# A change to a kernel

A Trainium2 kernel in raw Bass. Each change is traced through the code before it is run; then its result is given, and at the end why.

## The inputs

From the reference program:

~~~python
kernel_name = 'mk_perceiver_d2_seqx_r4_04de15'
~~~

The reference program's inputs, by name, type and shape:

~~~text
x: float32 [1, 256, 512]
ctx_2048: float32 [1, 4096, 512]
L0_xattn_ln_w: float32 [512]
L0_xattn_ln_b: float32 [512]
L0_xattn_wq: float32 [2048, 512]
L0_xattn_wq_scale: float32 []
L0_xattn_q_in_scale: float32 [512]
L0_xattn_wqx: float32 [2048, 512]
L0_xattn_wqx_scale: float32 []
L0_xattn_qx_in_scale: float32 [512]
L0_xattn_wk: float32 [1024, 512]
L0_xattn_wk_scale: float32 []
L0_xattn_k_in_scale: float32 [512]
L0_xattn_wv: float32 [1024, 512]
L0_xattn_wv_scale: float32 []
L0_xattn_v_in_scale: float32 [512]
L0_xattn_w_kv_x: float32 [2048, 512]
L0_xattn_qln_w: float32 [128]
L0_xattn_qln_b: float32 [128]
L0_xattn_kln_w: float32 [128]
L0_xattn_kln_b: float32 [128]
L0_xattn_qxln_w: float32 [128]
L0_xattn_qxln_b: float32 [128]
L0_xattn_kxln_w: float32 [128]
L0_xattn_kxln_b: float32 [128]
L0_xattn_wproj: float32 [512, 4096]
L0_xattn_proj_w_scale: float32 []
L0_xattn_proj_in_scale: float32 []
L0_xattn_proj_smooth: float32 [4096]
L0_attn_W_Q: float32 [16, 128, 512]
L0_attn_W_K: float32 [16, 128, 512]
L0_attn_W_V: float32 [16, 128, 512]
L0_attn_W_O: float32 [16, 512, 128]
L0_ffn_gate_w: float32 [2048, 512]
L0_ffn_up_w: float32 [2048, 512]
L0_ffn_down_w: float32 [512, 2048]
L1_xattn_Wq: float32 [512, 512]
L1_xattn_bq: float32 [512]
L1_xattn_Wkv: float32 [512, 1024]
L1_xattn_bkv: float32 [1024]
L1_xattn_Wp: float32 [512, 512]
L1_xattn_bp: float32 [512]
L1_attn_wq: float32 [2048, 512]
L1_attn_wk: float32 [512, 512]
L1_attn_wv: float32 [512, 512]
L1_attn_wo: float32 [512, 2048]
L1_ffn_gate_w: float32 [32, 512]
L1_ffn_w_gate_up: float32 [32, 512, 704]
L1_ffn_w_down: float32 [32, 352, 512]
L1_ffn_ws_gate_up: float32 [512, 1408]
L1_ffn_ws_down: float32 [704, 512]
~~~

## The kernel

This version passes the check below. Parts that the changes do not touch are left out, as marked.

~~~python
from contextlib import ExitStack
import concourse.bass as bass
import numpy as np
from concourse import mybir
F32 = mybir.dt.float32
BF16 = mybir.dt.bfloat16
U8 = mybir.dt.uint8
U16 = mybir.dt.uint16
U32 = mybir.dt.uint32
ALU = mybir.AluOpType
ACT = mybir.ActivationFunctionType
AX = mybir.AxisListType
P = 128
TOK = 256
NT = TOK // P
DM = 512
KC = DM // P
D = 128
SC = 4096
NCT = SC // P
NH = 16
# ... lines 22 to 43 left out
    def sb(self, name, shape, dt=F32):
        return self.memory.enter_context(self.nc.sbuf_tensor(f"{self.name}_{name}", shape, dt))
    def ps(self, name, shape, dt=F32):
        return self.memory.enter_context(self.nc.psum_tensor(f"{self.name}_{name}", shape, dt))
# ... lines 48 to 55 left out
class Chain:
    def __init__(self, eng, sem, base=0):
        self.eng, self.sem, self.base, self.n = eng, sem, base, 0
    def after(self, ins):
        self.n += 1
        ins.then_inc(self.sem, 1)
# ... lines 62 to 71 left out
def layernorm_stage(nc, name, C, x, xT, xn=None, second=None):
# ... lines 73 to 119 left out
def fp8_inputs_stage(nc, C, lnT, vec, quantised):
    with Stage(nc, "quant") as st:
        inv = st.sb("inv", [P, 4, KC])
# ... lines 123 to 141 left out
def fp8_projections_stage(nc, C, quantised, W, vecs, scales, qT, qxT, kT, v):
    HC = 4
    kinds = [
        (0, W["wq"], 4, (0, 1), qT), (1, W["wqx"], 4, (4, 5), qxT), (2, W["wk"], 2, (2, 3), kT), (3, W["wv"], 2, None, v)]
    with Stage(nc, "proj") as st:
# ... lines 147 to 159 left out
        first = [sum(k[2] for k in kinds[:i]) for i in range(4)]
        with nc.Block() as block:
            @block.sync
            def _(sp):
                for i, (_, src, n, _, _) in enumerate(kinds):
                    with sp.Fori(0, n // 2) as c:
                        for u in range(2):
                            sp.wait_ge(s_mm, c * 4 + 2 * (first[i] + u + 1))
# ... lines 168 to 170 left out
            def _(pe):
                pe.sem_inc(s_mm, 4)
                pe.sem_inc(s_tp, 2)
                for i, (k, _, n, ln, _) in enumerate(kinds):
                    with pe.Fori(0, n // 2) as c:
                        def project(u, t):
                            if t == 0:
                                pe.wait_ge(s_w[u], (c + first[i] // 2 + 1) * 16)
                            pe.wait_ge(s_mmf, c * 4 + (2 * first[i] + 2 * u + t + 1))
# ... lines 180 to 183 left out
                        def turn(u, t):
                            s = 2 * first[i] + 2 * u + t
                            pe.wait_ge(s_norm, c * 4 + (s + 3))
                            pe.wait_ge(s_tpf, c * 4 + (s + 1))
                            for h in range(HC):
                                mm = pe.transpose(tp[t][:, h, :], norm[t][:, h, :], C["ident"][:, :])
                            mm.then_inc(s_tp, 1)
# ... lines 191 to 198 left out
            def _(act):
                act.sem_inc(s_mmf, 2)
                for i, (k, _, n, ln, dst) in enumerate(kinds):
                    with act.Fori(0, n // 2) as c:
                        for u in range(2):
                            for t in range(NT):
                                s = 2 * first[i] + 2 * u + t
                                act.wait_ge(s_mm, c * 4 + (s + 5))
                                if ln is None:
                                    act.activation(dst[:, t, bass.ds(c * 1024 + u * 512, 512)],
                                                   mmp[t][:, :, :].rearrange("p a b -> p (a b)"), ACT.Copy,
                                                   scale=scales[:, k:k + 1]).then_inc(s_mmf, 1)
                                    continue
                                act.wait_ge(s_norm, c * 4 + (s + 1))
                                act.activation(raw[t][:, :, :], mmp[t][:, :, :], ACT.Copy,
                                               scale=scales[:, k:k + 1]).then_inc(s_mmf, 1)
# ... lines 215 to 217 left out
            def _(dve):
# ... lines 219 to 221 left out
                for i, (k, _, n, ln, dst) in enumerate(kinds):
                    if ln is None:
                        continue
                    with dve.Fori(0, n // 2) as c:
                        chain = Chain(dve, s_dve, c * PER + first[i] // 2 * PER)
                        link = chain.after
                        def normalise(u, t):
                            s = 2 * first[i] + 2 * u + t
                            dve.wait_ge(s_mmf, c * 4 + (s + 3))
                            for h in range(HC):
                                ins = dve.bn_stats(stats[:, h, :], raw[t][:, h, :])
                            chain.settle(ins)
                            for h in range(HC):
                                ins = dve.bn_aggr(mv[:, h, :], stats[:, h, :])
                            link(ins)
# ... lines 237 to 240 left out
                            for h in range(HC):
                                ins = dve.tensor_scalar(norm[t][:, h, :], raw[t][:, h, :], mv[:, h, 0:1], rstd[:, h:h + 1],
                                                        ALU.subtract, ALU.mult)
                            ins.then_inc(s_norm, 1)
                        def put(u, t):
                            s = 2 * first[i] + 2 * u + t
                            dve.wait_ge(s_tp, c * 4 + (s + 3))
                            dve.tensor_scalar(dst[:, bass.ds(c * 8 + u * 4, 4), t * P:(t + 1) * P], tp[t][:, :, :],
                                              vecs[:, ln[0]:ln[0] + 1], vecs[:, ln[1]:ln[1] + 1],
                                              ALU.mult, ALU.add).then_inc(s_tpf, 1)
                        steps = [(0, 0), (0, 1), (1, 0), (1, 1)]
                        for j, (u, t) in enumerate(steps):
                            normalise(u, t)
                            if j:
                                put(*steps[j - 1])
                        put(*steps[3])
                        assert chain.n == PER, chain.n
def self_attention_stage(nc, C, qT, kT, v, inv_smooth, cat):
    scale = D**-0.5
    with Stage(nc, "self") as st:
# ... lines 261 to 264 left out
        probT = [st.sb(f"probT{u}", [P, NT, TOK]) for u in range(2)]
        peak = st.sb("peak", [P, 2, NT])
        shift = st.sb("shift", [P, 2, NT])
        total = st.sb("total", [P, 2, NT])
        inv = st.sb("inv", [P, 2, NT])
        sp_ = [st.ps(f"scores{u}", [P, NT, TOK]) for u in range(2)]
        tp = [st.ps(f"tp{u}", [P, NT, TOK]) for u in range(2)]
        scaled = st.sb("scaled_out", [P, 2, TOK])
        op = st.ps("out", [P, 2, TOK])
        names = "staged scores shift exp norm turned probT out put dve"
        s_in, s_sc, s_sh, s_exp, s_norm, s_tp, s_pt, s_out, s_put, s_dve = (st.sem(n) for n in names.split())
        with nc.Block() as block:
            @block.gpsimd
            def _(pool):
                with pool.Fori(0, NG) as g:
                    pool.wait_ge(s_out, g * 2)
                    pool.tensor_copy(q[:, :, :], qT[:, bass.ds(g * 2, 2), :]).then_inc(s_in, 1)
                    pool.tensor_copy(k[:, :], kT[:, bass.ds(g, 1), :].rearrange("p a n -> p (a n)")).then_inc(s_in, 1)
                    pool.tensor_copy(val[:, :, :], v[:, :, bass.ds(g * D, D)]).then_inc(s_in, 1)
            @block.tensor
            def _(pe):
                with pe.Fori(0, NG) as g:
                    pe.wait_ge(s_in, g * 3 + 3)
                    pe.wait_ge(s_exp, g * 4)
# ... lines 289 to 292 left out
                    for u in range(2):
                        pe.wait_ge(s_norm, g * 2 + u + 1)
                        pe.wait_ge(s_pt, g * 2)
                        for t in range(NT):
                            for kt in range(NT):
                                mm = pe.transpose(tp[u][:, kt, t * P:(t + 1) * P], prob[u][:, t, kt * P:(kt + 1) * P],
                                                  C["ident"][:, :])
                        mm.then_inc(s_tp, 1)
                    pe.wait_ge(s_put, g)
                    for u in range(2):
                        pe.wait_ge(s_pt, g * 2 + u + 1)
                        for kt in range(NT):
                            mm = pe.matmul(op[:, u, :], val[:, kt, :], probT[u][:, kt, :], start=(kt == 0), stop=(kt == 1))
                        mm.then_inc(s_out, 1)
            @block.scalar
            def _(act):
                with act.Fori(0, NG) as g:
                    act.wait_ge(s_tp, g * 2)
                    act.wait_ge(s_norm, g * 2)
                    for u in range(2):
                        act.wait_ge(s_sh, g * 2 + u + 1)
                        for t in range(NT):
                            act.activation(prob[u][:, t, :], sp_[u][:, t, :], ACT.Exp, bias=shift[:, u, t:t + 1],
                                           scale=scale, accum_out=total[:, u, t:t + 1]).then_inc(s_exp, 1)
                    for u in range(2):
                        act.wait_ge(s_tp, g * 2 + u + 1)
                        act.wait_ge(s_out, g * 2)
                        act.copy(probT[u][:, :, :], tp[u][:, :, :]).then_inc(s_pt, 1)
            @block.vector
            def _(dve):
                PER = 8
                with dve.Fori(0, NG) as g:
                    chain = Chain(dve, s_dve, g * PER)
                    link = chain.after
                    for u in range(2):
                        dve.wait_ge(s_sc, g * 2 + u + 1)
                        link(dve.tensor_reduce(peak[:, u, :], sp_[u][:, :, :], AX.X, ALU.max))
                        dve.tensor_scalar(shift[:, u, :], peak[:, u, :], -scale, None, ALU.mult).then_inc(s_sh, 1)
                    for u in range(2):
                        dve.wait_ge(s_exp, g * 4 + 2 * u + 2)
                        link(dve.reciprocal(inv[:, u, :], total[:, u, :]))
                        link(dve.tensor_scalar(prob[u][:, 0, :], prob[u][:, 0, :], inv[:, u, 0:1], None, ALU.mult))
                        dve.tensor_scalar(prob[u][:, 1, :], prob[u][:, 1, :], inv[:, u, 1:2], None, ALU.mult) \
                           .then_inc(s_norm, 1)
                    dve.wait_ge(s_out, g * 2 + 2)
                    link(dve.tensor_tensor(scaled[:, :, :], op[:, :, :], inv_smooth[:, bass.ds(g * 2, 2)].unsqueeze(2)
                                           .to_broadcast([P, 2, TOK]), ALU.mult))
                    link(dve.tensor_scalar(cat[:, bass.ds(g * 2, 2), :], scaled[:, :, :], FP8_MAX, -FP8_MAX,
                                           ALU.min, ALU.max))
                    dve.sem_inc(s_put, 1)
                    assert chain.n == PER, chain.n
def wide_cross_attention_stage(nc, C, ctxT, wkv_dram, qxT, vecs, inv_smooth, cat):
    scale = D**-0.5
    QT = 8
    NQ = NCT // QT
    NS = SC // 512
# ... lines 349 to 367 stand in the diff
        inv = st.sb("inv", [P, 4])
        invrow = st.sb("invrow", [P, 2, TOK])
# ... lines 370 to 383 stand in the diff
                with sp.Fori(0, NG // 2) as i:
                    for e in range(2):
                        sp.wait_ge(s_a, i * (2 * A) + (e * A + NB))
                        sp.dma_start(w[e][:, :, :], wkv_dram[bass.ds(i * 2 + e, 1)].rearrange("a p k n -> (a p) k n")) \
                          .then_inc(s_w[e], 16)
            @block.gpsimd
# ... lines 390 to 396 stand in the diff
                        body(i, e)
            @block.tensor
            def _(pe):
                pe.sem_inc(s_a, 2 * A)
                def group(i, e):
                    def at(per, n):
                        return i * (2 * per) + (e * per + n)
                    def a_free(n):
                        pe.wait_ge(s_ac, at(A, n + 1))
                    def products(c):
                        for n in range(4 * c, 4 * c + 4):
                            a_free(n)
                            for j in range(2):
                                for kc in range(KC):
                                    t = 2 * n + j
                                    mm = pe.matmul(a[n % 4][:, j * 256:(j + 1) * 256], ctxT[:, kc, t * P:(t + 1) * P],
                                                   w[e][:, kc, :], start=(kc == 0), stop=(kc == KC - 1))
                            mm.then_inc(s_a, 1)
                    def turn_keys(c):
                        pe.wait_ge(s_kn, at(NQ, c + 1))
                        for m in range(2 * c, 2 * c + 2):
                            pe.wait_ge(s_bc, at(B, m + 1))
# ... lines 419 to 459 stand in the diff
                    for c in range(NQ):
# ... lines 461 to 475 stand in the diff
            def _(act):
                act.sem_inc(s_ac, 4)
                act.sem_inc(s_bc, 2)
                def group(i, e):
                    def at(per, n):
                        return i * (2 * per) + (e * per + n)
                    def keep_products(c):
                        for n in range(4 * c, 4 * c + 4):
                            act.wait_ge(s_a, at(A, 2 * A + n + 1))
                            both = a[n % 4][:, :].rearrange("p (j x) -> p j x", j=2)
                            act.copy(values[:, 2 * n:2 * n + 2, :], both[:, :, D:])
                            act.copy(keys[:, 2 * n:2 * n + 2, :], both[:, :, :D]).then_inc(s_ac, 1)
                    def keep_keys(c):
                        for m in range(2 * c, 2 * c + 2):
                            act.wait_ge(s_b, at(B, m + 1))
                            act.activation(keysT[:, m * 512:(m + 1) * 512], b[m % 2][:, :], ACT.Identity,
                                           bias=vecs[:, 7:8], scale=vecs[:, 6:7]).then_inc(s_bc, 1)
# ... lines 493 to 514 stand in the diff
                PER = 4 * 4 + 4 * 2 + 2 * 4
                def group(i, e):
                    def at(per, n):
                        return i * (2 * per) + (e * per + n)
                    chain = Chain(dve, s_dve, at(PER, 0))
                    link = chain.after
                    def normalise(c):
                        for j in range(QT):
                            if j % 2 == 0:
                                dve.wait_ge(s_ac, at(A, 4 + 4 * c + j // 2 + 1))
                            ins = dve.bn_stats(stats[:, j, :], keys[:, QT * c + j, :])
                        chain.settle(ins)
                        for j in range(QT):
                            ins = dve.bn_aggr(mv[:, j, :], stats[:, j, :])
                        link(ins)
                        dve.tensor_scalar(veps[:, :], mv[:, :, 1], EPS, None, ALU.add).then_inc(s_var, 1)
                        dve.wait_ge(s_std, at(NQ, c + 1))
                        link(dve.reciprocal(rstd[:, :], std[:, :]))
                        for j in range(QT):
# ... lines 534 to 560 stand in the diff
                        link(dve.tensor_scalar(cat[:, bass.ds(i * 4 + (NH + 2 * e + h), 1), :].rearrange("p a n -> p (a n)"),
                                               scaled[:, :], FP8_MAX, -FP8_MAX, ALU.min, ALU.max))
# ... lines 563 to 574 stand in the diff
def fp8_output_stage(nc, C, cat, w_dram, wscale, x):
    CH = 4
    with Stage(nc, "oproj") as st:
        power = st.sb("power", [P, CH * TOK], BF16)
        shifted = st.sb("shifted", [P, CH * TOK])
        lhs = st.sb("lhs", [P, 2 * NH, TOK])
        w = [st.sb(f"w{i}", [P, 4, DM]) for i in range(2)]
        acc = [st.ps(f"acc{t}", [P, DM]) for t in range(NT)]
        s_w = [st.sem(f"w_loaded{i}") for i in range(2)]
        s_q, s_mm, s_dve = (st.sem(n) for n in ("rounded", "products", "dve"))
        NCH = 2 * NH // CH
        with nc.Block() as block:
            @block.sync
            def _(sp):
                for c in range(NCH):
                    if c >= 2:
                        sp.wait_ge(s_mm, c - 1)
                    sp.dma_start(w[c % 2][:, :, :], w_dram[c]).then_inc(s_w[c % 2], 16)
            @block.vector
            def _(dve):
                link = Chain(dve, s_dve).after
                for c in range(NCH):
                    part = cat[:, CH * c:CH * (c + 1), :].rearrange("p a b -> p (a b)")
                    fp8_round(dve, link, part, power[:, :], shifted[:, :],
                              lhs[:, CH * c:CH * (c + 1), :].rearrange("p a b -> p (a b)"))
# ... lines 600 to 614 left out
def causal_attention_stage(nc, C, xT, A, x):
    scale = D**-0.5
    NP = NH // 2
    with Stage(nc, "causal") as st:
# ... lines 619 to 624 left out
        probT = [st.sb(f"probT{u}", [P, NT, TOK]) for u in range(2)]
# ... lines 626 to 628 left out
        peak = st.sb("peak", [P, 2, NT])
        shift = st.sb("shift", [P, 2, NT])
        total = st.sb("total", [P, 2, NT])
        inv = st.sb("inv", [P, 2, NT])
        pp = [st.ps(f"proj{i}", [P, 2, TOK]) for i in range(2)]
        sc = [st.ps(f"scores{u}", [P, NT, TOK]) for u in range(2)]
# ... lines 635 to 638 left out
        names = "wfree const masks proj proj_copied scores masked shift exp norm turned probT out z acc dve"
        (s_wf, s_c, s_mk, s_p, s_pc, s_sc, s_ms, s_sh, s_exp, s_norm, s_tp, s_pt, s_out, s_z, s_acc, s_dve) = (
            st.sem(n) for n in names.split())
        with nc.Block() as block:
            @block.sync
            def _(sp):
                with sp.Fori(0, NP // 2) as i:
                    for e in range(2):
                        sp.wait_ge(s_acc, i * 2 + (e + 1))
                        sp.dma_start(wqkv[e][:, :, :, :], A["wqkv0"][bass.ds(i * 2 + e, 1)].rearrange("a p j k n -> (a p) j k n")) \
                          .then_inc(s_w[e], 16)
                        sp.dma_start(wo[e][:, :, :], A["wo0"][bass.ds(i * 2 + e, 1)].rearrange("a p u n -> (a p) u n")) \
# ... lines 651 to 660 left out
            def _(pe):
                pe.sem_inc(s_acc, 2)
                pe.wait_ge(s_mk, 1)
                for t in range(NT):
                    pe.matmul(acc[t][:, :], C["ident"][:, :], zeros[:, :], start=True, stop=False,
                              skip_group_check=True)
                with pe.Fori(0, NP // 2) as i:
                    for e in range(2):
# ... lines 669 to 687 left out
                        for u in range(2):
# ... lines 689 to 691 left out
                            for t in range(NT):
                                for kt in range(NT):
# ... lines 694 to 702 left out
                        mm.then_inc(s_out, 1)
# ... lines 704 to 710 left out
            def _(act):
                act.sem_inc(s_pc, 2)
                with act.Fori(0, NP // 2) as i:
                    for e in range(2):
                        for j, dst in enumerate((q[:, :, :], k[:, :, :], v[:, :, :, :].rearrange("p t u d -> p t (u d)"))):
                            act.wait_ge(s_p, i * 6 + (3 * e + j + 1))
                            act.copy(dst, pp[(3 * e + j) % 2][:, :, :]).then_inc(s_pc, 1)
                        for u in range(2):
                            n = 2 * e + u
                            act.wait_ge(s_sh, i * 4 + (n + 1))
                            for t in range(NT):
                                act.activation(masked[u][:, t, :], masked[u][:, t, :], ACT.Exp, bias=shift[:, u, t:t + 1],
                                               accum_out=total[:, u, t:t + 1]).then_inc(s_exp, 1)
                        for u in range(2):
                            act.wait_ge(s_tp, i * 4 + (2 * e + u + 1))
                            act.copy(probT[u][:, :, :], tp[:, :, :]).then_inc(s_pt, 1)
            @block.vector
            def _(dve):
                PER = 6
                dve.wait_ge(s_mk, 3)
                with dve.Fori(0, NP // 2) as i:
                    for e in range(2):
                        chain = Chain(dve, s_dve, i * (2 * PER) + e * PER)
                        link = chain.after
                        for u in range(2):
# ... lines 736 to 742 left out
                            dve.tensor_scalar(shift[:, u, :], peak[:, u, :], -1.0, None, ALU.mult).then_inc(s_sh, 1)
                        for u in range(2):
                            dve.wait_ge(s_exp, i * 8 + (4 * e + 2 * u + 2))
# ... lines 746 to 749 left out
                        dve.wait_ge(s_out, i * 2 + (e + 1))
# ... lines 751 to 756 left out
def mx_dequantise(dve, link, src, stat, power, shifted, out):
    NB = DM // 32
# ... lines 759 to 819 left out
def ffn_stage(nc, C, xn, weights, x):
    NF = 4
    with Stage(nc, "ffn") as st:
# ... lines 823 to 837 left out
        with nc.Block() as block:
            @block.vector
            def _(dve):
# ... lines 841 to 843 left out
                for n, (f, t) in enumerate(steps):
# ... lines 845 to 849 left out
                    ins = dve.tensor_tensor(h[b][:, :], h[b][:, :], up[b][:, :], ALU.mult)
                    ins.then_inc(s_u, 1)
# ... lines 852 to 858 left out
            def _(act):
                for t in range(NT):
                    act.wait_ge(s_t, t + 1)
                    act.copy(xT[:, :, t * P:(t + 1) * P], tp[t][:, :].rearrange("p (k n) -> p k n", n=P)).then_inc(s_c, 1)
                def keep(n):
                    act.wait_ge(s_t, n + 3)
                    act.copy(hT[:, n, :, :].rearrange("p a b -> p (a b)"), tp[n % 2][:, :]).then_inc(s_c, 1)
                for n, (f, t) in enumerate(steps):
# ... lines 867 to 869 left out
                    act.activation(e_neg[n % 2][:, :], gate[n % 2][:, :], ACT.Exp, scale=-1.0).then_inc(s_e, 1)
# ... lines 871 to 874 left out
            def _(pe):
                def turn(n):
                    pe.wait_ge(s_q, n + 1)
                    if n >= 2:
                        pe.wait_ge(s_c, n - 1)
                    for j in range(4):
                        mm = pe.transpose(tp[n % 2][:, j * P:(j + 1) * P], deq[n % 2][:, j * P:(j + 1) * P], C["ident"][:, :])
                    mm.then_inc(s_t, 1)
# ... lines 883 to 940 left out
def int8_queries_stage(nc, C, A, xT, qrows, qscale):
    HD = 32
    with Stage(nc, "xq") as st:
        w = st.sb("w", [P, KC, DM])
        bias = st.sb("bias", [P, DM])
# ... lines 946 to 950 left out
        s_in, s_mm, s_q, s_t, s_dve = (st.sem(n) for n in ("loaded", "products", "rounded", "turned", "dve"))
        with nc.Block() as block:
            @block.sync
            def _(sp):
                sp.dma_start(w[:, :, :], A["x_wq"]).then_inc(s_in, 16)
                sp.dma_start(bias[:, :], A["x_bq"]).then_inc(s_in, 16)
            @block.tensor
            def _(pe):
                pe.wait_ge(s_in, 32)
# ... lines 960 to 971 left out
            def _(dve):
                link = Chain(dve, s_dve).after
                dve.wait_ge(s_in, 32)
# ... lines 975 to 999 left out
def int8_cross_attention_stage(nc, C, A, ctxT, qrows, qscale, outT):
    HD, HC, CC = 32, 4, 4
    NS = SC // 512
    LN255 = float(np.log(255.0))
    with Stage(nc, "int8") as st:
# ... lines 1005 to 1010 left out
        values = st.sb("values", [P, NCT, P], BF16)
# ... lines 1012 to 1019 left out
        NPT = 4
        probT = [st.sb(f"probT{i}", [P, 2 * TOK, 2], BF16) for i in range(NPT)]
        peaks = [st.sb(f"peaks{i}", [P, NS]) for i in range(2)]
        peak = st.sb("peak", [P, 1])
        shift = st.sb("shift", [P, 2 * HC])
        totals = st.sb("totals", [P, 2 * HC, NS])
        total = st.sb("total", [P, 2 * HC])
# ... lines 1027 to 1061 left out
        (s_in, s_a, s_aa, s_ad, s_b, s_ba, s_bd, s_vq, s_kf, s_kp, s_pk, s_exp, s_sc, s_row,
         s_out, s_put, s_vt, s_dve, s_pool, s_free, s_hi) = (st.sem(n) for n in names.split())
        def exponentials(h):
            return ring_a.reader(use_a["second", 2 * h + 1, NS - 1])[1]
        NA, NB_ = len(ring_a.readers), len(ring_b.readers)
        with nc.Block() as block:
            @block.sync
            def _(sp):
                with sp.Fori(0, CC) as c:
                    sp.wait_ge(s_free, c * 3)
                    sp.dma_start(w[:, :, :], A["x_wkv"][bass.ds(c, 1)].rearrange("a p k n -> (a p) k n")).then_inc(s_w, 16)
                    sp.dma_start(kbias[:, :], A["x_bk"][bass.ds(c, 1)].rearrange("a p n -> (a p) n")).then_inc(s_w, 16)
                    sp.dma_start(vbias[:, :], A["x_bv"][bass.ds(c, 1)].rearrange("a p n -> (a p) n")).then_inc(s_w, 16)
            @block.gpsimd
            def _(pool):
                with pool.Fori(0, CC) as c:
                    pool.wait_ge(s_put, c)
                    pool.tensor_copy(q[:, :, :], qrows[:, bass.ds(c * HC, HC), :]).then_inc(s_in, 1)
                    pool.tensor_copy(qs[:, :, :], qscale[:, :, bass.ds(c * HC, HC)]).then_inc(s_in, 1)
                    chain = Chain(pool, s_pool, c * (4 * NS))
                    for n in range(NS):
                        pool.wait_ge(s_kf, c * NS + n + 1)
                        pool.wait_ge(s_b, c * NB_ + (0 if n < 2 else 4 + 2 * (n - 1)))
# ... lines 1085 to 1093 left out
            def _(pe):
                with pe.Fori(0, CC) as c:
                    def a_free(n):
                        who = ring_a.before(n)
                        if who is None:
                            pe.wait_ge(s_put, c)
                        elif who[0] == "act":
                            pe.wait_ge(s_aa, c * ring_a.count("act") + who[1])
                        else:
                            pe.wait_ge(s_ad, c * ring_a.count("dve") + who[1])
                    def b_free(n):
                        who = ring_b.before(n)
                        if who is None:
                            pe.wait_ge(s_put, c)
# ... lines 1108 to 1112 left out
                    for n in range(NS):
# ... lines 1114 to 1117 left out
                        mm.then_inc(s_a, 1)
# ... lines 1119 to 1150 left out
                    for step in order:
# ... lines 1152 to 1158 left out
                        elif what == "turn":
# ... lines 1160 to 1163 left out
                            for k in range(2):
                                for t in range(NT):
                                    kt = 2 * j + k
# ... lines 1167 to 1300 left out
        bias = st.sb("bias", [P, DM])
        acc = [st.ps(f"acc{t}", [P, DM]) for t in range(NT)]
        s_in, s_mm, s_dve = (st.sem(n) for n in ("loaded", "products", "dve"))
# ... lines 1304 to 1325 left out
        def sb(name, shape, dt=F32):
            return memory.enter_context(nc.sbuf_tensor(name, shape, dt))
# ... lines 1328 to 1421 left out
                    def scores(h):
                        pe.wait_ge(s_rd, g * NX + h + 2)
                        if h >= 1:
                            pe.wait_ge(s_v, g * 2 + 2)
                        pe.wait_ge(s_sd, g * HG + max(h - 1, 0))
                        for jt in range(NT):
                            mm = pe.matmul(psc[h % 2][:, jt, :], keyT[:, jt * P:(jt + 1) * P], query[h % 2][:, :],
                                           start=True, stop=True)
                        mm.then_inc(s_s, 1)
                    def weigh(h):
                        pe.wait_ge(s_v, g * 2 + 2)
                        pe.wait_ge(s_sd, g * HG + h + 1)
                        pe.wait_ge(s_z, g * HG + h)
                        for jt in range(NT):
                            mm = pe.matmul(po[:, :], val[:, jt, :], sc[h % 2][:, jt, :], start=(jt == 0), stop=(jt == NT - 1))
                        mm.then_inc(s_o, 1)
# ... lines 1438 to 1475 left out
                    def put(h):
                        act.wait_ge(s_o, g * HG + h + 1)
                        act.wait_ge(s_acc, g * HG + max(h - 1, 0))
                        act.copy(z[h % 2][:, :], po[:, :]).then_inc(s_z, 1)
# ... lines 1480 to 1530 left out
        earlier = st.sb("earlier", [P, 2, P])
        before = st.sb("before", [P, NE, NE])
# ... lines 1533 to 1539 left out
        peak = st.sb("peak", [P, 1])
        total = st.sb("total", [P, 1])
        inv = st.sb("inv", [P, 1])
# ... lines 1543 to 1549 left out
        (s_in, s_mm, s_top, s_sh, s_e, s_pos, s_cf, s_t, s_st, s_sp, s_dve) = (st.sem(n) for n in names.split())
# ... lines 1551 to 1700 left out
        py = st.ps("py", [CAP, DM])
# ... lines 1702 to 1705 left out
        (s_c, s_pick, s_g, s_xb, s_gu, s_e, s_h, s_dn, s_y, s_put, s_ret, s_dve) = (st.sem(n) for n in names.split())
# ... lines 1707 to 1824 left out
                def put(n, b):
                    dve.wait_ge(s_ret, n(-1 + CREDIT))
                    dve.scalar_tensor_tensor(out=puts[b][:, :], in0=slot_rows[:, bass.ds(n(0), 1), :].rearrange("p a n -> p (a n)"),
                                             scalar=lane[:, 0:1],
                                             in1=coef_rows[:, bass.ds(n(0), 1), :].rearrange("p a n -> p (a n)"),
                                             op0=ALU.is_equal, op1=ALU.mult).then_inc(s_put, 1)
# ... lines 1831 to 1868 left out
    A = {}
# ... lines 1870 to 1886 left out
        A[k] = turned(x[n + k], 512)
# ... lines 1888 to 1916 left out
    C = {}
    inv_freq = 1.0 / 10000.0 ** (np.arange(0, D, 2, dtype=np.float32) / np.float32(D))
    freq = np.arange(TOK, dtype=np.float32)[:, None] * inv_freq[None, :].astype(np.float32)
    turn = np.concatenate([freq, freq], 1).T
    C["rope"] = np.stack([np.cos(turn), np.sin(turn)], 1).astype(np.float32)
    perm = np.zeros((P, P), np.float32)
    half = np.arange(P // 2)
# ... lines 1924 to 1936 left out
def build(nc, A, out, stop=99, start=0):
    with ExitStack() as memory:
        def sb(name, shape, dt=F32):
            return memory.enter_context(nc.sbuf_tensor(name, shape, dt))
        x = sb("x_res", [P, NT, DM])
        ident = sb("ident", [P, P])
        ident16 = sb("ident16", [P, P], BF16)
        C = {"ident": ident, "ident16": ident16}
# ... lines 1945 to 1973 left out
        def sb(name, shape, dt=F32):
            return memory.enter_context(nc.sbuf_tensor(name, shape, dt))
# ... lines 1976 to 1983 left out
        qxT = sb("qxT", [P, NH, TOK])
# ... lines 1985 to 2028 left out
    A = {k: nc.dram_tensor(f"hbm_{k}", v.shape, mybir.dt.from_np(v.dtype), kind="ExternalInput").ap()
         for k, v in arrays.items()}
# ... lines 2031 to 2034 left out
~~~

## The check

Each version is built for the chip and then run in the instruction-level simulator with its race detector on. The run must end, and the outputs must be finite and agree with the reference within bounds. A version can fail by a data race, a semaphore race, a deadlock, NaN or inf, wrong values, a read of memory that it has not written, or a refusal by the build. The simulator fills memory that was never written with NaN and refuses most reads of bytes that still belong to an earlier tile.

## Change 1, to the kernel above

~~~diff
--- before.py
+++ after.py
@@ -349,19 +349,19 @@
     NB = NCT // 2
     with Stage(nc, "wide") as st:
         w = [st.sb(f"w{i}", [P, KC, 2 * D]) for i in range(2)]
-        q = [st.sb(f"q{i}", [P, 2, TOK]) for i in range(1)]
+        q = st.sb("q", [P, 2, TOK])
         keysT = st.sb("keysT", [P, SC])
         values = st.sb("values", [P, NCT, D])
         s = [st.sb(f"s{i}", [P, SC]) for i in range(3)]
         keys = s[2][:, :].rearrange("p (n d) -> p n d", d=D)
         NPT = 4
-        probT = [st.sb(f"probT{i}", [P, 2, TOK]) for i in range(NPT)]
+        probT = [st.sb(f"probT{i}", [P, 4, P]) for i in range(NPT)]
         stats = st.sb("stats", [P, QT, 6])
         mv = st.sb("mv", [P, QT, 2])
         veps = st.sb("veps", [P, QT])
         std = st.sb("std", [P, QT])
         rstd = st.sb("rstd", [P, QT])
-        peaks = st.sb("peaks", [P, NS // 2])
+        peaks = st.sb("peaks", [P, NS])
         peak = st.sb("peak", [P, 1])
         shift = st.sb("shift", [P, 4])
         total = st.sb("total", [P, 4])
@@ -370,14 +370,15 @@
         scaled = st.sb("scaled", [P, TOK])
         a = [st.ps(f"a{i}", [P, 512]) for i in range(4)]
         b = [st.ps(f"b{i}", [P, 512]) for i in range(2)]
-        o = st.ps("o", [P, 2, TOK])
-        r = st.ps("r", [P, 2, TOK])
+        bank = [st.ps(f"head{h}", [P, 2, TOK]) for h in range(2)]
+        o, r = ([bank[h][:, k, :] for h in range(2)] for k in range(2))
         s_w = [st.sem(f"w_loaded{i}") for i in range(2)]
         names = ("staged a_done a_copied var std keys_norm b_done b_copied shift exp inv row out put dve")
         (s_in, s_a, s_ac, s_var, s_std, s_kn, s_b, s_bc, s_sh, s_exp, s_inv, s_row, s_out, s_put, s_dve) = (
             st.sem(n) for n in names.split())
         A = NB + 4 * NS
-        B = NCT // 4 + 2 * NB
+        KB = NCT // 4
+        B = KB + 4 * KB
         with nc.Block() as block:
             @block.sync
             def _(sp):
@@ -390,7 +391,7 @@
             def _(pool):
                 with pool.Fori(0, NG) as g:
                     pool.wait_ge(s_a, g * A + 2 * A)
-                    pool.tensor_copy(q[0][:, :, :], qxT[:, bass.ds(g * 2, 2), :]).then_inc(s_in, 1)
+                    pool.tensor_copy(q[:, :, :], qxT[:, bass.ds(g * 2, 2), :]).then_inc(s_in, 1)
             def each_group(eng, body):
                 with eng.Fori(0, NG // 2) as i:
                     for e in range(2):
@@ -419,41 +420,39 @@
                             for j in range(4):
                                 mm = pe.transpose(b[m % 2][:, j * P:(j + 1) * P], keys[:, 4 * m + j, :], C["ident"][:, :])
                             mm.then_inc(s_b, 1)
-                    def scores(unit):
+                    def score(unit, n):
                         h, t = unit // 2, unit % 2
-                        for n in range(NS):
-                            a_free(NB + unit * NS + n)
-                            if unit == 0:
-                                pe.wait_ge(s_bc, at(B, 2 + n + 1))
-                            pe.matmul(a[(NB + unit * NS + n) % 4][:, :], q[0][:, h, t * P:(t + 1) * P],
-                                      keysT[:, n * 512:(n + 1) * 512], start=True, stop=True).then_inc(s_a, 1)
-                    def weighted_values(h):
-                        pe.wait_ge(s_exp, at(4, 2 * h + 2))
-                        for n in range(NB + 2):
-                            if n < NB:
-                                m = NCT // 4 + h * NB + n
-                                pe.wait_ge(s_bc, at(B, m + 1))
-                                for j in range(2):
-                                    for t in range(NT):
-                                        kt = 2 * n + j
-                                        mm = pe.transpose(b[m % 2][:, j * TOK + t * P:j * TOK + (t + 1) * P],
-                                                          s[(2 * h + t) % 3][:, kt * P:(kt + 1) * P], C["ident"][:, :])
-                                mm.then_inc(s_b, 1)
-                            if n >= 2:
-                                m = NCT // 4 + h * NB + n - 2
-                                pe.wait_ge(s_bc, at(B, 2 + m + 1))
-                                if n == 2 and h == 0:
-                                    pe.wait_ge(s_put, at(2, 0))
-                                for j in range(2):
-                                    kt = 2 * (n - 2) + j
-                                    mm = pe.matmul(o[:, h, :], values[:, kt, :], probT[m % NPT][:, j, :],
-                                                   start=(kt == 0), stop=(kt == NCT - 1))
-                                if n == NB + 1:
-                                    mm.then_inc(s_out, 1)
+                        a_free(NB + unit * NS + n)
+                        if unit == 0:
+                            pe.wait_ge(s_bc, at(B, 2 + n + 1))
+                        pe.matmul(a[(NB + unit * NS + n) % 4][:, :], q[:, h, t * P:(t + 1) * P],
+                                  keysT[:, n * 512:(n + 1) * 512], start=True, stop=True).then_inc(s_a, 1)
+                    def turn(m):
+                        unit, n = divmod(m, KB)
+                        if n == 0:
+                            pe.wait_ge(s_exp, at(4, unit + 1))
+                        pe.wait_ge(s_bc, at(B, KB + m + 1))
+                        for j in range(4):
+                            kt = 4 * n + j
+                            mm = pe.transpose(b[m % 2][:, j * P:(j + 1) * P], s[unit % 3][:, kt * P:(kt + 1) * P],
+                                              C["ident"][:, :])
+                        mm.then_inc(s_b, 1)
+                    def weigh(m):
+                        unit, n = divmod(m, KB)
+                        h, t = unit // 2, unit % 2
+                        pe.wait_ge(s_bc, at(B, 2 + KB + m + 1))
+                        if m == 0:
+                            pe.wait_ge(s_put, at(2, 0))
+                        for j in range(4):
+                            kt = 4 * n + j
+                            mm = pe.matmul(o[h][:, t * P:(t + 1) * P], values[:, kt, :], probT[m % NPT][:, j, :],
+                                           start=(kt == 0), stop=(kt == NCT - 1))
+                        if t == 1 and n == KB - 1:
+                            mm.then_inc(s_out, 1)
                     def inverse_rows(h):
                         pe.wait_ge(s_inv, at(2, h + 1))
                         for t in range(NT):
-                            mm = pe.matmul(r[:, h, t * P:(t + 1) * P], inv[:, 2 * h + t:2 * h + t + 1].to_broadcast([P, P]),
+                            mm = pe.matmul(r[h][:, t * P:(t + 1) * P], inv[:, 2 * h + t:2 * h + t + 1].to_broadcast([P, P]),
                                            C["ident"][:, :], start=True, stop=True)
                         mm.then_inc(s_row, 1)
                     pe.wait_ge(s_w[e], i * 16 + 16)
@@ -461,15 +460,24 @@
                         products(c)
                         if c:
                             turn_keys(c - 1)
+                    pe.wait_ge(s_in, at(1, 1))
+                    for n in range(NS - 2):
+                        score(0, n)
                     turn_keys(NQ - 1)
-                    pe.wait_ge(s_in, at(1, 1))
-                    scores(0)
-                    scores(1)
-                    scores(2)
-                    weighted_values(0)
-                    inverse_rows(0)
-                    scores(3)
-                    weighted_values(1)
+                    for n in range(NS - 2, NS):
+                        score(0, n)
+                    for n in range(NS):
+                        score(1, n)
+                    for m in range(4 * KB):
+                        if m < 2 * KB:
+                            score(2 + m // KB, m % KB)
+                        turn(m)
+                        if m >= 2:
+                            weigh(m - 2)
+                        if m == 2 * KB + 2:
+                            inverse_rows(0)
+                    weigh(4 * KB - 2)
+                    weigh(4 * KB - 1)
                     inverse_rows(1)
                 each_group(pe, group)
             @block.scalar
@@ -493,22 +501,28 @@
                     def roots(c):
                         act.wait_ge(s_var, at(NQ, c + 1))
                         act.activation(std[:, :], veps[:, :], ACT.Sqrt).then_inc(s_std, 1)
-                    def unit(n):
-                        for j in range(NS):
-                            act.wait_ge(s_a, at(A, 2 * A + NB + n * NS + j + 1))
-                            act.copy(s[n % 3][:, j * 512:(j + 1) * 512], a[(NB + n * NS + j) % 4][:, :]).then_inc(s_ac, 1)
-                        act.wait_ge(s_sh, at(4, n + 1))
-                        act.wait_ge(s_ac, at(A, 4 + NB + (n + 1) * NS))
-                        act.activation(s[n % 3][:, :], s[n % 3][:, :], ACT.Exp, bias=shift[:, n:n + 1], scale=scale,
-                                       accum_out=total[:, n:n + 1]).then_inc(s_exp, 1)
+                    def keep_scores(unit, first, last):
+                        for j in range(first, last):
+                            act.wait_ge(s_a, at(A, 2 * A + NB + unit * NS + j + 1))
+                            act.copy(s[unit % 3][:, j * 512:(j + 1) * 512], a[(NB + unit * NS + j) % 4][:, :]).then_inc(s_ac, 1)
+                    def exponentials(unit):
+                        act.wait_ge(s_sh, at(4, unit + 1))
+                        act.wait_ge(s_ac, at(A, 4 + NB + (unit + 1) * NS))
+                        act.activation(s[unit % 3][:, :], s[unit % 3][:, :], ACT.Exp, bias=shift[:, unit:unit + 1], scale=scale,
+                                       accum_out=total[:, unit:unit + 1]).then_inc(s_exp, 1)
                     for c in range(NQ):
                         keep_products(c)
                         if c:
                             keep_keys(c - 1)
                         roots(c)
+                    keep_scores(0, 0, NS - 2)
                     keep_keys(NQ - 1)
-                    for n in range(4):
-                        unit(n)
+                    keep_scores(0, NS - 2, NS)
+                    for unit in range(1, 4):
+                        keep_scores(unit, 0, 2)
+                        exponentials(unit - 1)
+                        keep_scores(unit, 2, NS)
+                    exponentials(3)
                 each_group(act, group)
             @block.vector
             def _(dve):
@@ -534,27 +548,28 @@
                             row = keys[:, QT * c + j, :]
                             ins = dve.tensor_scalar(row, row, mv[:, j, 0:1], rstd[:, j:j + 1], ALU.subtract, ALU.mult)
                         ins.then_inc(s_kn, 1)
-                    def maximum(n):
-                        for j in range(0, NS, 2):
-                            dve.wait_ge(s_ac, at(A, 4 + NB + n * NS + j + 2))
-                            ins = dve.tensor_reduce(peaks[:, j // 2:j // 2 + 1], s[n % 3][:, j * 512:(j + 2) * 512],
-                                                    AX.X, ALU.max)
+                    def part_maximum(unit, j):
+                        dve.wait_ge(s_ac, at(A, 4 + NB + unit * NS + j + 2))
+                        part = unit % 2 * (NS // 2) + j // 2
+                        return dve.tensor_reduce(peaks[:, part:part + 1], s[unit % 3][:, j * 512:(j + 2) * 512],
+                                                 AX.X, ALU.max)
+                    def maximum(unit, ins):
                         link(ins)
-                        link(dve.tensor_reduce(peak[:, :], peaks[:, :], AX.X, ALU.max))
-                        dve.tensor_scalar(shift[:, n:n + 1], peak[:, :], -scale, None, ALU.mult).then_inc(s_sh, 1)
-                    def keep_probabilities(h):
+                        half = unit % 2 * (NS // 2)
+                        link(dve.tensor_reduce(peak[:, :], peaks[:, half:half + NS // 2], AX.X, ALU.max))
+                        dve.tensor_scalar(shift[:, unit:unit + 1], peak[:, :], -scale, None, ALU.mult).then_inc(s_sh, 1)
+                    def inverse(h):
                         dve.wait_ge(s_exp, at(4, 2 * h + 2))
                         dve.reciprocal(inv[:, 2 * h:2 * h + 2], total[:, 2 * h:2 * h + 2]).then_inc(s_inv, 1)
-                        for n in range(NB):
-                            m = NCT // 4 + h * NB + n
-                            dve.wait_ge(s_b, at(B, m + 1))
-                            dve.tensor_copy(probT[m % NPT][:, :, :].rearrange("p a b -> p (a b)"), b[m % 2][:, :]) \
-                               .then_inc(s_bc, 1)
+                    def keep_turned(m):
+                        dve.wait_ge(s_b, at(B, KB + m + 1))
+                        dve.tensor_copy(probT[m % NPT][:, :, :].rearrange("p a b -> p (a b)"), b[m % 2][:, :]) \
+                           .then_inc(s_bc, 1)
                     def put(h):
                         dve.wait_ge(s_row, at(2, h + 1))
-                        link(dve.tensor_copy(invrow[:, h, :], r[:, h, :]))
+                        link(dve.tensor_copy(invrow[:, h, :], r[h]))
                         dve.wait_ge(s_out, at(2, h + 1))
-                        link(dve.tensor_tensor(scaled[:, :], o[:, h, :], invrow[:, h, :], ALU.mult))
+                        link(dve.tensor_tensor(scaled[:, :], o[h], invrow[:, h, :], ALU.mult))
                         link(dve.tensor_tensor(scaled[:, :], scaled[:, :],
                                                inv_smooth[:, bass.ds(i * 4 + (NH + 2 * e + h), 1)].to_broadcast([P, TOK]),
                                                ALU.mult))
@@ -563,12 +578,23 @@
                         dve.sem_inc(s_put, 1)
                     for c in range(NQ):
                         normalise(c)
-                    for n in range(3):
-                        maximum(n)
-                    keep_probabilities(0)
-                    put(0)
-                    maximum(3)
-                    keep_probabilities(1)
+                    for unit in range(2):
+                        for j in range(0, NS, 2):
+                            ins = part_maximum(unit, j)
+                        maximum(unit, ins)
+                    for m in range(4 * KB):
+                        keep_turned(m)
+                        unit, n = divmod(m, KB)
+                        if unit < 2 and n % 2 == 1:
+                            ins = part_maximum(2 + unit, n - 1)
+                            if n == KB - 1:
+                                maximum(2 + unit, ins)
+                                if unit == 0:
+                                    inverse(0)
+                        if m == 2 * KB + 4:
+                            put(0)
+                        if m == 3 * KB + 1:
+                            inverse(1)
                     put(1)
                     assert chain.n == PER, chain.n
                 each_group(dve, group)
~~~

### Trace

**Step 1, hunks in order.**
- Storage: `q` becomes one tensor. `probT` goes from [P,2,256] to [P,4,128], the same 2 KiB. `peaks` goes from 4 to 8 columns.
- PSUM: `o` and `r` move from one bank each to `bank[h]`, with o[h] in the first KiB and r[h] in the second. `KB = 8`, `B = 8 + 32`.
- Pool: the copy writes `q` directly.
- PE functions: `score`, `turn` and `weigh` replace the larger loops. They touch a[4], b[2], probT[4], head banks, s_a, s_b, s_bc, s_exp, s_put, s_out.
- PE order: six scores come before the last `turn_keys`, scores of units 2 and 3 interleave with turns 0..15, and `inverse_rows(0)` sits at m=18.
- Act: `keep_scores` and `exponentials` are split, and exponentials(u-1) comes after two copies of unit u.
- DVE: `part_maximum` is woven into `keep_turned`, inverse(0) is at m=7, put(0) at m=20, inverse(1) at m=25.

**Step 2, constants.** NS=8, NB=16, NCT=32, NQ=4. A = 16+32 = 48, as before. The old B = 8+2*16 = 40 and the new B = 8+4*8 = 40. Per group s_a gets 16 products plus 32 scores = 48, and s_bc gets 8 from Act plus 32 from DVE = 40. The PSUM banks are 4+2+2 = 8, a full house that fits.

**Step 3, new shapes and names.** `o, r` unpack a two-item generator into lists of [P,256] access patterns. `o[h][:, t*P:(t+1)*P]` is [P,128], and stationary `values[:, kt, :]` with moving `probT[..][:, j, :]` gives D by 128 tokens. `turn` takes key block kt=4n+j from a 128-token unit and writes 128 columns of b. Four fill 512 fp32, one bank. The flattened probT is 512 columns, matching b. SBUF grows by 16 bytes at `peaks`; the outer allocations are partly left out, so no sum can be formed.

**Step 4, the a ring.** PE order is products 0..15, then scores (0,0)..(0,7), (1,·), (2,·), (3,·), since m<16 gives `score(2 + m // KB, m % KB)`. Act copies in exactly that order. `a_free(NB+unit*8+n)` waits for index+1 with credit 4, so the copy four places earlier is finished. Group 0, score(0,0): s_ac >= 17 means 13 copies, index 12 done; index 16 uses a[0] as 12 did. Last: index 47 waits 48, copy 43 done.

**Step 5, early scores.** Does score(0,5) read unwritten keysT? It waits s_bc >= 2+6 = 8, credit 2 plus six key copies, and `keep_keys(0..2)` supplies precisely six before `keep_scores(0, 0, NS - 2)`. Scores 6 and 7 follow turn_keys(3). Meanwhile Act writes s[0], while unturned keys live in s[2]. The q wait, `pe.wait_ge(s_in, at(1, 1))`, moved ahead of score(0,0), and Pool's threshold g*48+96 still means every earlier group's score has completed.

**Step 6, the b ring and two incrementers of s_bc.** turn(0) waits 9: credit 2 plus seven copies, which frees b[0]. turn(31) waits 40, thus copy index 37, turned block 29, the same bank. Could Act's eight increments mix with DVE's? Score(0,7) waited for all eight key copies before turn(0), and DVE copies only after turn(0). At group end weigh(31) waits 2+8+32 = 42, all 40 copies, before the next group's turn_keys. The increment sets are separated on both sides.

**Step 7, probT.** keep_turned(m) overwrites slot m%4 last read by weigh(m-4). PE issues weigh(m-4) in trip m-2, ahead of turn(m); the Trainium skill, on TensorE, states that MATMULs start and complete in program order. Therefore s_b at KB+m+1 covers that read. weigh(m) waits 2+8+m+1, copy m itself.

**Step 8, reuse of s.** Unit 3 writes s[0]. score(3,0) is issued at m=8 after turn(7), the last read of unit 0, and Act copies only on its s_a. Unit 2 writes s[2], formerly keys: every keys transpose precedes score(0,6). In the next group, keep_products overwrites values and s[2] only after its product matmul, queued behind weigh(31). DVE's reads of unit u are complete by s_sh, which Act waits for before the in-place Exp; turns wait s_exp unit+1.

**Step 9, deadlock.**
- Act after keep_scores(1,0,2) needs shift 0: DVE has unit 0's eight copies, no dependency on turns.
- m=0: score(2,0) needs copy (1,4), available after exponentials(0). turn(0) needs s_exp 1, met.
- Act then takes (2,0) and (2,1). Score(2,1) follows turn(0), which needs nothing further. Exponentials(1) needs maximum(1), performed before DVE's m loop.
- DVE m=1 waits for copy (2,1), whose score precedes turn(1). A middle trip, m=5: score(2,5) comes before turn(5), and DVE copies turn 5 before asking for copies 4 and 5.
- m=7: maximum(2), then inverse(0) waits s_exp 2, which depends on nothing later. Act can then reach exponentials(2) after scores (3,0),(3,1).
- m=15: maximum(3). PE turn(16) needs s_exp 3, turn(24) needs s_exp 4; both are reachable.
- PE m=18 has s_inv 1. DVE m=20 gets s_row and s_out 1, already issued by PE at trips 18 and 17. DVE m=25 gets s_exp 4. No cycle appears.

**Step 10, head banks.** Is a partial sum cleared? In bank 0 the t=0 group ends at weigh(7), t=1 runs weigh(8..15), and inverse_rows(0) comes after weigh(16), which is in bank 1. The Trainium skill on PSUM says `first_mm` clears bits, not data, and no open group in the same bank suffers. Bank 1 gets inverse_rows(1) only after weigh(31). Does DVE collide? put(0) waits s_row and s_out while PE works on bank 1, a and b. The next write to bank 0 is next group's weigh(0), behind `pe.wait_ge(s_put, at(2, 0))`, both puts of the previous group. Bank 1 follows later.

**Step 11, DVE chain and small tensors.** maximum still has two links, four times = 8; put has four, twice = 8; normalise is unchanged, so PER 32 holds, though the chain's wait lines are left out. Part indices for unit 2 are n-1 = 0,2,4,6, and the last `ins` is linked. Units 2 and 3 rewrite peaks halves whose earlier reduce was linked. total[0:2] is read by inverse(0) before the later shift that releases next group's Exp. inv[0:2] is rewritten only after put waited s_row. exponentials(u)'s s_ac threshold is passed by two later copies too, but all come from Act's FIFO, in order.

**Step 12, weighing.** No fault was found. The riskiest new access is o[h] and r[h] sharing a bank; it is closed by inverse_rows(0) standing after weigh(15) and by the s_row, s_out and s_put waits. What remains is unseen space and chain code. The forecast is a pass.

Verdict before the run: it passes the check (chance of passing: 92 in 100).

### Result

The version passed the check.

## Why change 1 passed

A near version failed with a data race:

~~~text
PsumBankConflict: PSUM bank conflict (core 0): DVE READ(wide_o) and the earlier PE WRITE(wide_o) both use PSUM bank 6, partitions 0-31, and nothing orders them: the earlier instruction is PE instruction #681 and engine DVE is only synchronized with PE instructions through #662.
Prior Instruction I-2241 :  PE Matmult out=[dt.float32@wide_o_set+256:[[512, 128], [1, 128]]] in=[dt.float32@wide_probT0_set+256:[[512, 128], [1, 128]], dt.float32@wide_values_set+2304:[[4096, 128], [1, 128]]] start_tensor_calc=False stop_tensor_calc=False tile_size=(128, 128) tile_position=(0, 0) 
[cut]
~~~

From that version to this one:

~~~diff
--- before.py
+++ after.py
@@ -371,6 +371,6 @@
         a = [st.ps(f"a{i}", [P, 512]) for i in range(4)]
         b = [st.ps(f"b{i}", [P, 512]) for i in range(2)]
-        o = st.ps("o", [P, 2, TOK])
-        r = st.ps("r", [P, 2, TOK])
+        bank = [st.ps(f"head{h}", [P, 2, TOK]) for h in range(2)]
+        o, r = ([bank[h][:, k, :] for h in range(2)] for k in range(2))
         s_w = [st.sem(f"w_loaded{i}") for i in range(2)]
         names = ("staged a_done a_copied var std keys_norm b_done b_copied shift exp inv row out put dve")
@@ -446,5 +446,5 @@
                         for j in range(4):
                             kt = 4 * n + j
-                            mm = pe.matmul(o[:, h, t * P:(t + 1) * P], values[:, kt, :], probT[m % NPT][:, j, :],
+                            mm = pe.matmul(o[h][:, t * P:(t + 1) * P], values[:, kt, :], probT[m % NPT][:, j, :],
                                            start=(kt == 0), stop=(kt == NCT - 1))
                         if t == 1 and n == KB - 1:
@@ -453,5 +453,5 @@
                         pe.wait_ge(s_inv, at(2, h + 1))
                         for t in range(NT):
-                            mm = pe.matmul(r[:, h, t * P:(t + 1) * P], inv[:, 2 * h + t:2 * h + t + 1].to_broadcast([P, P]),
+                            mm = pe.matmul(r[h][:, t * P:(t + 1) * P], inv[:, 2 * h + t:2 * h + t + 1].to_broadcast([P, P]),
                                            C["ident"][:, :], start=True, stop=True)
                         mm.then_inc(s_row, 1)
@@ -568,7 +568,7 @@
                     def put(h):
                         dve.wait_ge(s_row, at(2, h + 1))
-                        link(dve.tensor_copy(invrow[:, h, :], r[:, h, :]))
+                        link(dve.tensor_copy(invrow[:, h, :], r[h]))
                         dve.wait_ge(s_out, at(2, h + 1))
-                        link(dve.tensor_tensor(scaled[:, :], o[:, h, :], invrow[:, h, :], ALU.mult))
+                        link(dve.tensor_tensor(scaled[:, :], o[h], invrow[:, h, :], ALU.mult))
                         link(dve.tensor_tensor(scaled[:, :], scaled[:, :],
                                                inv_smooth[:, bass.ds(i * 4 + (NH + 2 * e + h), 1)].to_broadcast([P, TOK]),
~~~

The easiest place to break is DVE's `put(0)` at m == 20. It reads o[0] while PE already runs head 1's `weigh`. The deciding line is `bank = [st.ps(f"head{h}", [P, 2, TOK]) for h in range(2)]`: o[0] and r[0] share one bank, o[1] and r[1] another. During `put(0)` PE writes only head 1's bank and b: the last score is issued at m = 15, and turn(23) waits for a copy that DVE makes after `put(0)`. Head 0's next write is the next group's `weigh(0)`, behind `pe.wait_ge(s_put, at(2, 0))`.

The near version kept both heads of o in one bank. Its message names a DVE read of wide_o against a PE write at wide_o_set+256, which is h=1, t=0. values+2304 is kt=18 and probT0+256 is j=2, so the write is from `weigh(20)`, start and stop both False. The DVE read is likely the `scaled` product of `put(0)`: s_out covers head 0 only, up to `weigh(15)`. The bytes differ but the bank is one. The message states the bank rule, and the Trainium skill's PSUM page agrees: different engines on one bank and quadrant need ordering even at disjoint columns.

Inside head 0's bank, `inverse_rows(0)` follows `weigh(15)`, so its start flag cuts no open sum.

On a chip. No chip run of this version is shown, and a pass in the simulator leaves that open.

The trace in hindsight. The forecast was right. Step 10 decided it: DVE in `put(0)` against PE in the other bank, with s_put guarding reuse; the near run confirms that this was the real risk.
Step 11: "Part indices for unit 2 are n-1 = 0,2,4,6" is false. Those are the j values; the peaks columns are j // 2 = 0, 1, 2, 3.
Step 11: the s_ac threshold "is passed by two later copies too" holds for units 0 to 2; `exponentials(3)` has no later copy behind it.
Step 10: "while PE works on bank 1, a and b" is false for a. No score is issued after trip 15, and PE cannot reach the next group before `put(0)` ends.
The other counts recount correctly. The pass settles, for the simulator, the doubts on outer space and on the chain's wait lines, both resting on left-out code.

To carry over. When a change lets PE start one head's matmuls while DVE still reads another head's result, check which PSUM bank each head occupies, not only which columns. A semaphore for the finished head does not order the other head's later writes to the same bank, those that PE issues after the increment.
